# A change to a kernel

A Trainium2 kernel in raw Bass. Each change is traced through the code before it is run; then its result is given, and at the end why.

## The inputs

From the reference program:

~~~python
kernel_name = 'mk_recurrent_d1_jaxref_r4_5720d6'
~~~

The reference program's inputs, by name, type and shape:

~~~text
L0_attn_x: float32 [2, 2048, 256]
L0_attn_Ws: float32 [16, 256]
L0_attn_bs: float32 [16]
L0_attn_Wi: float32 [16, 256]
L0_attn_bi: float32 [16]
L0_attn_Wo: float32 [256, 16]
L0_attn_bo: float32 [256]
L0_attn_Wg: float32 [256, 256]
L0_attn_bg: float32 [256]
L0_attn_ln_w: float32 [256]
L0_attn_ln_b: float32 [256]
L0_attn_A: float32 [16, 16]
L0_ffn_input_ids: int32 [2, 128]
L0_ffn_gate_w: float32 [16, 256]
L0_ffn_gate_b: float32 [16]
L0_ffn_w13: float32 [16, 256, 256]
L0_ffn_w2: float32 [16, 256, 128]
L0_ffn_w13_s: float32 [256, 256]
L0_ffn_w2_s: float32 [256, 128]
~~~

## The kernel

This version passes the check below. Parts that the changes do not touch are left out, as marked.

~~~python
import concourse.bass as bass
from concourse import mybir
from contextlib import ExitStack
import numpy as np
PHASE_TILES = (12, 8, 12)
GROUP_TILES = (4, 4, 4, 8, 4, 4, 4)
# ... lines 7 to 13 stand in the diff
                        h_states):
    f32, f16, bf16, i32, u32 = (mybir.dt.float32, mybir.dt.float16, mybir.dt.bfloat16, mybir.dt.int32,
                                mybir.dt.uint32)
    ALU, ACT, AX = mybir.AluOpType, mybir.ActivationFunctionType, mybir.AxisListType
    P = 128
    T, D = x.shape
    KD = D // P
    NT = T // P
    E = router_wt.shape[2]
    N = rec_at.shape[0]
    F = w2t.shape[0]
    TOPK = 4
    ROUTE_SCALE = 2.5
    EPS = 1e-5
    BT = 4
    NB = NT // BT
    BW = BT * P
    G = P // N
    L = 16
    C = BW // L
    SEQS = 2
    XS, WS = 16.0, 64.0
    DESCALE = 1.0 / (XS * WS)
    GT = 2 * BT
    NG = NT // GT
# ... lines 39 to 49 stand in the diff
    FIRST_GROUPS = [g for g in range(NGRP) if GRP0[g] < TILE0[1]]
# ... lines 51 to 61 stand in the diff
    STAGES = 4
    SPLIT3 = ((0, 0), (0, 1), (1, 0))
    SLOTS = 3
    ORDER_E = (E, *range(E))
    RS = 2 * E
    NHALF = NT // 2
    HK = 3 * N + 3
    PASSES = T // SEQS // L - 1
    VL = 8
    ROOT_GUESS, ROOT_STEPS = float(0x5F3759DF), 3
    SCALE_STEPS = 6 + 3 * ROOT_STEPS
    X_RING, XN_RING = 4, 6
    XB_RING, YS_RING, AHEAD = 6, 5, 5
    XB_SHIFT = 2
    FT = 2
    NU = NT // FT
# ... lines 78 to 88 stand in the diff
            return ctx.enter_context(nc.sbuf_tensor(name, shape, dt))
        def sem(name):
            return ctx.enter_context(nc.semaphore(name))
        w_all = sb("w_all", [P, E, WE], f16)
        w_shared = sb("w_shared", [P, WE], f16)
        mix_sb = sb("mix_sb", [P, NT, D])
        sh_hT = sb("sh_hT", [P, 2, T], f16)
        xn_parts = sb("xn_parts", [P, XN_RING, BT, 2, D], f16)
        fin_flat = xn_parts[:, :, :, :, :].rearrange("p r b i d -> p (r b i d)").bitcast(f32)
        fin_y = fin_flat[:, 0:FIN_RING * FT * TOPK * D].rearrange("p (r n k d) -> p r n k d", r=FIN_RING, n=FT, k=TOPK)
        fin_sum = fin_y[:, :, :, 0, :]
        x_ring = sb("x_ring", [P, X_RING, BT, D])
        x_flat = x_ring[:, :, :, :].rearrange("p r b d -> p (r b d)")
        H_rows = x_flat[:, 0:T // 2].bitcast(f16)
        r_at = G * D
        u_sb = x_flat[:, r_at:r_at + BW].rearrange("p (c j) -> p c j", j=L)
        H = [x_flat[:, r_at + (1 + i) * BW:r_at + (2 + i) * BW].rearrange("p (c j) -> p c j", j=L) for i in range(2)]
        H_p = x_flat[:, r_at + 3 * BW:r_at + 4 * BW].bitcast(f16).rearrange("p (i c j) -> p i c j", i=2, j=L)
        u_tok = x_flat[:, r_at + BW:r_at + 2 * BW].rearrange("p (i g n) -> p i g n", i=BT, g=G)
# ... lines 108 to 111 left out
        xn_f = sb("xn_f", [P, 2, BT, D])
# ... lines 113 to 117 left out
        xT_at = [mix_sb[:, (b + 1) * BT:(b + 2) * BT, :].rearrange("p n d -> p (n d)") for b in range(NB - 1)]
        xT_at.append(y_ring[:, :, :, :].rearrange("p r b d -> p (r b d)")[:, 0:BT * D])
        xT = [v.bitcast(f16).rearrange("p (i k t) -> p i k t", i=2, k=KD) for v in xT_at]
        w_stage = sb("w_stage", [P, STAGES, WH])
# ... lines 122 to 127 left out
        scratch, at = mix_sb[:, NT - 6:NT, :].rearrange("p n d -> p (n d)"), [0]
# ... lines 129 to 141 left out
        stats = sb("stats", [P, NT, 6])
        mean_var = sb("mean_var", [P, NT, 2])
        var2 = sb("var2", [P, 2, NT])
        rstd2 = sb("rstd2", [P, 2, NT])
        newton = sb("newton", [P, 2, NT])
        xs_scale, xs_bias = sb("xs_scale", [P, NT]), sb("xs_bias", [P, NT])
        q_bias, z_ratio = sb("q_bias", [P, NT]), sb("z_ratio", [P, NT])
# ... lines 149 to 161 left out
        bias_in, bias_f = sb("bias_in", [1, D]), sb("bias_f", [1, D])
        bias_part = sb("bias_part", [1, 3, D], f16)
        outw_f, outw_c, outw_rows = sb("outw_f", [P, D]), sb("outw_c", [P, D], f16), sb("outw_rows", [P, D], f16)
        silu_first = sb("silu_first", [P, 1])
        start = [sb(f"start{i}", [P, C]) for i in range(2)]
        differ, differ_max, flag = sb("differ", [P, C]), sb("differ_max", [P, 1]), sb("flag", [1, 1], i32)
        scores = sb("scores", [P, NT, E])
        biased = sb("biased", [P, GT, E])
        top8, idx8 = sb("top8", [P, GT, 8]), sb("idx8", [P, GT, 8], u32)
        idx_h = sb("idx_h", [P, GT, TOPK], f16)
        iota_e, open_row = sb("iota_e", [P, E], f16), sb("open_row", [P, E])
        place = sb("place", [P, 2])
        chosen = sb("chosen", [P, NT, TOPK, E], f16)
        chosen_2 = sb("chosen_2", [P, GT, 2, E], f16)
        chosen_any = sb("chosen_any", [P, NT, E], f16)
        NREG = 3 + len(LAST_GROUPS)
        count_i, pages_i = sb("count_i", [P, 2, E], i32), sb("pages_i", [P, 2, E], i32)
        page_end = sb("page_end", [P, NREG, E])
        new_pages = [sb(f"new_pages{i}", [P, 2, E]) for i in range(2 + len(LAST_GROUPS))]
# ... lines 181 to 187 stand in the diff
        passed, passed_n = sb("passed", [P, NREG, E]), sb("passed_n", [P, 1])
        passed_h = sb("passed_h", [P, 1], f16)
        experts_i = sb("experts_i", [1, P], i32)
        slot_e, slot_jump = sb("slot_e", [P, GT, E]), sb("slot_jump", [P, 2, GT, E])
# ... lines 192 to 198 stand in the diff
        GATES = [GATE, bank[3]]
        RANK_BANK = [bank[3], bank[1], bank[7]]
        RANK_SETS = 3
        AT_COUNT, AT_EXPERTS = 192, 256
        EXPERT_BANK = [bank[3], bank[7], bank[7]]
        GU, HT, YP, SP = [bank[2], bank[3]], bank[4], bank[5], [bank[6], bank[7]]
        x_view = x.rearrange("(n p) d -> p n d", p=P)
        o_view = out.rearrange("(n p) d -> p n d", p=P)
        xs_view = x_slots.rearrange("(b p) w -> p b w", p=P)
        ys_view = y_slots.rearrange("(b p) d -> p b d", p=P)
        def routed(n, part, tiles=1):
            at_ = n % NHALF * RS
            v = ROUTE[n // NHALF][:, at_:at_ + tiles * RS].rearrange("p (n e) -> p n e", e=RS)
            return v[:, :, part * E:(part + 1) * E]
        SCAN = bank[6]
        def scan_cols(j):
            return SCAN[:, j * C:(j + 1) * C]
        def scan_count(p, j):
            return p * (L + 1) + j + 1
        def rank_cols(g):
            first = 0 if g == SECOND_GROUP else (g - (SECOND_GROUP + 1) * (g > SECOND_GROUP)) * BT * E
# ... lines 220 to 223 left out
        def expert_cols(t):
            first = KNOWN[t - 1] if t else 0
            return EXPERT_BANK[t][0:1, AT_EXPERTS:AT_EXPERTS + KNOWN[t] - first]
# ... lines 227 to 232 left out
        w_in = [sem(f"w_in{i}") for i in range(STAGES)]
        filled = [sem(f"filled{s}") for s in range(NPHASE)]
# ... lines 235 to 247 left out
        x_lo, xT_lo, choose_step, any_done, page_step, slot_step = (
            sem("x_lo"), sem("xT_lo"), sem("choose_step"), sem("any_done"), sem("page_step"), sem("slot_step"))
# ... lines 250 to 263 left out
        u_made, tanh_done, h_hi_state = sem("u_made"), sem("tanh_done"), sem("h_hi_state")
        pair_xT, pair_silu, pair_hi, pair_y = sem("pair_xT"), sem("pair_silu"), sem("pair_hi"), sem("pair_y")
        q_done, silu_done = sem("q_done"), sem("silu_done")
        x_t, logits, ranked, counted, experts_mm = (sem("x_t"), sem("logits"), sem("ranked"), sem("counted"),
                                                    sem("experts_mm"))
        sh_up_g, sh_up_u, gate_mm, u_t = sem("sh_up_g"), sem("sh_up_u"), sem("gate_mm"), sem("u_t")
        state_b_mm, gate_b_mm = sem("state_b_mm"), sem("gate_b_mm")
        scan_mm, flag_mm, mix_mm, sh_down = sem("scan_mm"), sem("flag_mm"), sem("mix_mm"), sem("sh_down")
        pair_t, pair_gu, pair_ht, pair_down = sem("pair_t"), sem("pair_gu"), sem("pair_ht"), sem("pair_down")
        fb_sum, fb_state, fb_next, fb_copied, fb_end_act, fb_end_dve = (
            sem(f"fb_{k}") for k in ("sum", "state", "next", "copied", "end_act", "end_dve"))
        def take(eng, s):
            eng.wait_ge(s, 1)
            eng.sem_inc(s, -1)
        def differs(eng):
            eng.wait_ge(flag_step, 3)
            return eng.value_load(flag[0:1, 0:1], min_val=0, max_val=P * C)
        U_SLOT = 4
        SILU, PRODUCT, ADD, STORE = 6, 7, 8, 11
# ... lines 283 to 297 stand in the diff
            for p in range(2):
                at_ = slot - SCAN0[p]
                if 0 <= at_ < 24 and at_ % 3 < 2:
                    return p, at_ // 3 * 2 + at_ % 3
            return None
        def unit_place(slot, offset):
            return UNIT_SLOT.get(slot - offset)
        def in_tail(c, offset):
            return c >= len(UNIT_PAIR) or SLOTS * UNIT_PAIR[c] + offset >= SLOTS * (NPAIR + 2)
        def tile_order(c):
            if c < NU - 1:
                return [(k, j) for k in range(TOPK) for j in range(FT)]
            return [(k, j) for j in range(FT) for k in range(TOPK)]
        def xb_at(n):
            return (n + XB_SHIFT) % XB_RING
        def under(n):
            first, width = xb_at(n) * PW // 2, PW // 2
            stages = range(first // WH, (first + width - 1) // WH + 1)
            return [max(w for w in range(E + 1) if w % STAGES == i) for i in stages]
# ... lines 317 to 320 left out
        def _(eng):
            def load_x(b):
                if b >= X_RING:
                    eng.wait_ge(x_normed, b - X_RING + 1)
                eng.dma_start(x_ring[:, b % X_RING, :, :], x_view[:, b * BT:(b + 1) * BT, :]).then_inc(x_in[b % X_RING], 16)
            def load_weights(n):
                e_idx, i = ORDER_E[n], n % STAGES
                if n >= STAGES:
                    eng.wait_ge(w_lo, n - STAGES + 1)
                eng.dma_start(w_stage[:, i, 0:WG], w13t[:, e_idx, :]).then_inc(w_in[i], 16)
                eng.dma_start(w_stage[:, i, WG:WH], w2t[:, e_idx, :]).then_inc(w_in[i], 16)
            def fill(s, first, end):
                rows = x_slots[first * P:end * P, :].rearrange("(p b) w -> p b w", p=P)
                eng.dma_start(rows, zero_h[:, None, :].to_broadcast([P, end - first, 2 * D])).then_inc(filled[s], 16)
            for b in range(X_RING):
                load_x(b)
            load_weights(0)
            eng.wait_ge(zeroed, 1)
            fill(0, 0, E)
            eng.wait_ge(zeroed, 5)
            for g in range(G):
                eng.dma_start(rec_bd[g * N:(g + 1) * N, g * N:(g + 1) * N], rec_at).then_inc(rec_in, 16)
            for n in range(1, STAGES):
                load_weights(n)
            for b in range(X_RING, NB):
# ... lines 346 to 355 stand in the diff
                    eng.wait_ge(w_lo, max(under(n)) + 1)
                if n >= XB_RING:
                    eng.wait_ge(pair_t, n - XB_RING + 1)
# ... lines 359 to 367 stand in the diff
                eng.wait_ge(pair_y, n + 1)
                eng.dma_start(ys_view[:, b:b + 2, :], y_ring[:, n % YS_RING, :, :]).then_inc(y_out[n % YS_RING], 16)
            def load_x_again(c):
                r = c % XF_RING
                if c >= XF_RING:
                    eng.wait_ge(summed, c - XF_RING + 1)
                eng.dma_start(x_fin[:, r, :, :], x_view[:, c * FT:(c + 1) * FT, :]).then_inc(xf_in[r], 16)
            def load_x_quiet(c):
                r = c % XM_RING
                if c == 0:
                    eng.wait_ge(h_lo_state, 1)
                if c >= XM_RING:
                    eng.wait_ge(mix_done, c - XM_RING + 1)
                eng.dma_start(x_m[:, r, :, :], x_view[:, c * FT:(c + 1) * FT, :]).then_inc(xm_in[r], 16)
            def store_states():
                eng.wait_ge(h_hi_state, 1)
                eng.wait_ge(h_lo_state, 1)
                eng.dma_start(h_states, H_p[:, :, :, :].rearrange("p i c j -> p (i c j)")).then_inc(h_stored, 16)
            def place_states():
                eng.wait_ge(h_stored, 16)
                eng.wait_ge(h_ones, 1)
                for row, i in enumerate((0, 1, 0)):
                    eng.dma_start(H_rows[row * N:(row + 1) * N, :].rearrange("n (g c) -> n g c", g=G),
                                  h_states.rearrange("(g n) (i c) -> i n g c", g=G, i=2)[i]).then_inc(h_placed, 16)
            def store_out(c):
                eng.wait_ge(summed, c + 1)
                eng.dma_start(o_view[:, c * FT:(c + 1) * FT, :], mix_sb[:, c * FT:(c + 1) * FT, :]).then_inc(stored, 16)
            def beside(slot):
                if slot == PARTS + 1:
                    store_states()
                if slot == STATES_SLOT:
                    place_states()
                if (c := mix_place(slot, -5)) is not None:
                    load_x_quiet(c)
                if (c := unit_place(slot, -6)) is not None:
                    load_x_again(c)
                if (c := unit_place(slot, STORE)) is not None:
                    store_out(c)
# ... lines 406 to 417 stand in the diff
                load_x_again(c)
                if in_tail(c - 1, STORE):
                    store_out(c - 1)
            for j in range(FT):
                n = (NU - 1) * FT + j
                eng.wait_ge(summed, NU + j)
                eng.dma_start(o_view[:, n, :], mix_sb[:, n, :]).then_inc(stored, 16)
            eng.wait_ge(stored, 16 * (NU - 1 + FT))
        @block.gpsimd
        def _(eng):
            for t in (zero_h[:, :], ident_h[:, :], ident_f[:, :], shift_f[:, :], rec_bd[:, :], zero_e[:, :]):
                eng.memset(t, 0.0).then_inc(zeroed, 1)
            for t in (ones_col[:, :], ones_h[:, :], before_h[:, :]):
                eng.memset(t, 1.0).then_inc(ones_set, 1)
            eng.iota(iota_e[:, :], pattern=[[1, E]], base=0, channel_multiplier=0,
                     allow_small_or_imprecise_dtypes=True).then_inc(iota_set, 1)
            eng.iota(open_row[:, :], pattern=[[P, E]], base=0, channel_multiplier=0,
                     allow_small_or_imprecise_dtypes=True).then_inc(iota_set, 1)
            eng.iota(place[:, :], pattern=[[KNOWN[1], 2]], base=E, channel_multiplier=1,
                     allow_small_or_imprecise_dtypes=True).then_inc(iota_set, 1)
            for j, (t, base) in enumerate(((ident_h, 0), (ident_f, 0), (shift_f, N))):
                eng.wait_ge(zeroed, j + 2)
                eng.affine_select(out=t[:, :], in_=t[:, :], compare_op=ALU.not_equal, fill=1.0, base=base,
                                  pattern=[[-1, P]], channel_multiplier=1).then_inc(diagonal, 1)
            eng.wait_ge(ones_set, 3)
            eng.affine_select(out=before_h[:, :], in_=before_h[:, :], compare_op=ALU.is_gt, fill=0.0, base=0,
                              pattern=[[1, P]], channel_multiplier=-1).then_inc(before_set, 1)
            eng.wait_ge(diagonal, 3)
            eng.memset(shift_f[:, P // SEQS:P // SEQS + N], 0.0).then_inc(shifted, 1)
            def slot_x(s):
                for n in range(TILE0[s], TILE0[s] + PHASE_TILES[s]):
# ... lines 449 to 455 stand in the diff
                            out=x_slots,
                            out_offset=bass.IndirectOffsetOnAxis(ap=slot_u[:, n * TOPK + k:n * TOPK + k + 1], axis=0),
                            in_=xn_parts[:, b % XN_RING, n % BT, :, :].rearrange("p i d -> p (i d)"),
                            in_offset=None).then_inc(x_slotted[b], 16)
            def gather_y(c):
                r = c % FIN_RING
                if c == 0 or READY_PAIR[c] > READY_PAIR[c - 1]:
                    for n in range(READY_PAIR[c] - YS_RING, READY_PAIR[c]):
                        eng.wait_ge(y_out[n % YS_RING], y_landed(n))
                if c == 0:
                    for b in range(NB):
                        eng.wait_ge(x_slotted[b], 16 * TOPK * BT)
                if c >= FIN_RING:
                    eng.wait_ge(product, c - FIN_RING + 1)
                for k, j in tile_order(c):
                    n = c * FT + j
                    eng.indirect_dma_start(
                        out=fin_y[:, r, j, k, :], out_offset=None, in_=y_slots[0:2 * READY_PAIR[c] * P, :],
                        in_offset=bass.IndirectOffsetOnAxis(ap=slot_u[:, n * TOPK + k:n * TOPK + k + 1], axis=0))\
                        .then_inc(y_last if c == NU - 1 and j == 0 else y_in[r][k], 16)
# ... lines 476 to 480 left out
            for c in range(NU):
                gather_y(c)
        @block.tensor
        def _(eng):
# ... lines 485 to 489 left out
            def x_transpose_part(b, part):
                s, made, taken = b % XN_RING, (x_hi, x_lo)[part], (xT_hi, xT_lo)[part]
                eng.wait_ge(made, b + 1)
                if b == NB - 1 and part == 1:
                    eng.wait_ge(slots_made, SECOND_GROUP + 1)
                    eng.wait_ge(page_step, PAGE0[SECOND_GROUP] + 17)
                if b:
                    eng.wait_ge(taken, b)
                transposed(part, lambda j: xn_parts[:, s, j % BT, part, (j // BT) * P:(j // BT + 1) * P], 2 * BT, x_t)
# ... lines 499 to 501 left out
            def route_batch(b):
# ... lines 503 to 507 left out
                for i in range(BT):
                    n = b * BT + i
# ... lines 510 to 514 left out
            def rank(g):
# ... lines 516 to 518 left out
                if g == SECOND_GROUP:
                    eng.wait_ge(xT_lo, NB - 1)
                if g == LAST_GROUPS[0]:
                    eng.wait_ge(u_made, 1)
                elif g in LAST_GROUPS:
                    eng.wait_ge(slots_made, g)
                    eng.wait_ge(page_step, PAGE0[g])
# ... lines 526 to 528 left out
                for n in range(t0) if g < SECOND_GROUP else ():
# ... lines 530 to 536 left out
            def count(i):
                first, last = ((0, TILE0[1] - 1) if i == 0 else
                               (GRP0[SECOND_GROUP + i - 1], GRP0[SECOND_GROUP + i - 1] + GROUP_TILES[SECOND_GROUP + i - 1] - 1))
# ... lines 540 to 542 left out
            def experts(t):
                first = KNOWN[t - 1] if t else 0
                at_ = first if t < 2 else 0
                eng.wait_ge(passed_step, 3 * t + 3)
                if t == 1:
                    eng.wait_ge(slots_made, LAST_GROUPS[0] + 1)
                    eng.wait_ge(page_step, PAGE0[LAST_GROUPS[1]])
                if t == 2:
                    eng.wait_ge(slots_made, NGRP)
                eng.matmul(expert_cols(t), passed_h[:, :], ident_h[:, at_:at_ + KNOWN[t] - first], start=True,
                           stop=True).then_inc(experts_mm, 1)
# ... lines 554 to 589 left out
                for half, bk, signal in ((0, SG, sh_up_g), (1, SU, sh_up_u)):
                    steps = [(k, px, pw) for k in range(KD) for px, pw in SPLIT3]
                    for j, (k, px, pw) in enumerate(steps):
                        at_w = pw * WH + (2 * k + half) * F
                        mm = eng.matmul(bk[:, :], w_shared[:, at_w:at_w + F], xT[b][:, px, k, :], start=j == 0,
                                        stop=j == len(steps) - 1)
                    mm.then_inc(signal, 1)
            eng.wait_ge(diagonal, 1)
            x_transpose(0)
            x_transpose_part(1, 0)
            eng.wait_ge(router_split, 2)
            eng.wait_ge(state_step, KD + 4)
            route_batch(0)
            x_transpose_part(1, 1)
            route_batch(1)
            x_transpose(2)
            route_batch(2)
            eng.wait_ge(before_set, 1)
            for g in FIRST_GROUPS:
# ... lines 609 to 615 stand in the diff
                shared_up(b)
                if b == SECOND_AT:
# ... lines 618 to 623 stand in the diff
                    gates(b, 1)
            expert_value = {}
            def load_experts(b0):
                t = min(t for t in range(NPHASE) if b0 < E + KNOWN[t])
                eng.wait_ge(experts_step, t + 1)
                at_ = b0 - E
                values = nc.values_load_multi_w_load_instructions(
                    expert_of[0:1, at_:at_ + VL], engines=[eng.engine], min_val=0, max_val=E - 1,
                    skip_runtime_bounds_check_because="a count of at most E experts, clamped to E - 1 on the chip")[1]
                for i, v in enumerate(values):
                    expert_value[b0 + i] = v
            def weights_of(b, first, end):
                if b < E:
                    return w_all[:, b, first:end]
                return w_all[:, bass.ds(expert_value[b], 1), first:end]
            def pair_x(n):
                eng.wait_ge(xb_in[n % XB_RING], 16 * (n // XB_RING + 1))
                if n >= 2:
                    eng.wait_ge(pair_xT, n - 1)
# ... lines 643 to 685 left out
            def u_transpose():
# ... lines 687 to 689 left out
                for i in range(BT):
# ... lines 691 to 740 left out
            def shared_down(c):
                if c == 0:
                    eng.wait_ge(slots_made, NGRP)
                    eng.wait_ge(page_step, PAGE0[LAST_GROUPS[-1]] + 8)
# ... lines 745 to 755 left out
            def beside(slot):
                if slot == 1:
                    u_transpose()
                if slot in RANK_SLOT:
                    rank(RANK_SLOT[slot])
                    count(RANK_SLOT[slot] - SECOND_GROUP + 1)
                if slot in EXPERT_SLOT:
                    experts(EXPERT_SLOT[slot])
# ... lines 764 to 793 left out
            for c in range(len(UNIT_PAIR), NU):
                shared_down(c)
        @block.vector
        def _(eng):
            def norm_stats(b):
                eng.wait_ge(x_in[b % X_RING], 16 * (b // X_RING + 1))
                for n in range(b * BT, (b + 1) * BT):
                    eng.bn_stats(stats[:, n, :], x_ring[:, b % X_RING, n % BT, :]).then_inc(bn_done, 1)
                for n in range(b * BT, (b + 1) * BT):
                    eng.wait_ge(bn_done, n + 1)
                    eng.bn_aggr(mean_var[:, n, :], stats[:, n, :]).then_inc(bn_agg, 1)
            def norm_scale(g):
# ... lines 806 to 811 left out
                eng.tensor_scalar(t.bitcast(i32), var2[:, :, r].bitcast(i32), 1, None,
                                  ALU.arith_shift_right).then_inc(scale_step, 1)
                eng.wait_ge(scale_step, base + 3)
                eng.tensor_scalar(y.bitcast(i32), t.bitcast(i32), -1.0, ROOT_GUESS, ALU.mult, ALU.add).then_inc(scale_step, 1)
# ... lines 816 to 844 left out
            def choose_scores(g):
                nt, at_ = GROUP_TILES[g], GRP_STEPS[g]
                r = slice(GRP0[g], GRP0[g] + nt)
                eng.wait_ge(scored, (GRP0[g] + nt - 1) // BT + 1)
# ... lines 849 to 886 left out
            def pages_first():
# ... lines 888 to 896 left out
                eng.tensor_tensor_scan(end, f, zero_e[:, :], float(E), ALU.add, ALU.add).then_inc(page_step, 1)
                eng.tensor_scalar(full_rows[:, :], f, float(P), None, ALU.mult).then_inc(page_step, 1)
                eng.wait_ge(page_step, 5)
                eng.scalar_tensor_tensor(out=jump_0[:, :], in0=end, scalar=-float(P), in1=open_row[:, :], op0=ALU.mult,
                                         op1=ALU.add).then_inc(page_step, 1)
                eng.scalar_tensor_tensor(out=first_row[:, :], in0=end, scalar=float(P), in1=full_rows[:, :], op0=ALU.mult,
                                         op1=ALU.subtract).then_inc(page_step, 1)
            def room_first():
                eng.wait_ge(page_step, 7)
                eng.scalar_tensor_tensor(out=room[0][:, :], in0=full_rows[:, :], scalar=float(P), in1=count_cols(0),
                                         op0=ALU.add, op1=ALU.subtract).then_inc(page_step, 1)
                eng.wait_ge(page_step, 8)
                eng.scalar_tensor_tensor(out=row_at[0][:, :], in0=open_row[:, :], scalar=float(P), in1=room[0][:, :],
                                         op0=ALU.add, op1=ALU.subtract).then_inc(page_step, 1)
            def pages_second():
                base, both = PAGE0[SECOND_GROUP], new_pages[1]
                full, touched = both[:, 0, :], both[:, 1, :]
# ... lines 914 to 916 left out
                eng.tensor_tensor(over[:, :], count_cols(1), room[0][:, :], ALU.subtract).then_inc(page_step, 1)
                eng.wait_ge(page_step, base + 1)
                eng.tensor_scalar(count_i[:, 0, :], over[:, :], 0.0, 0.0, ALU.add, ALU.max).then_inc(page_step, 1)
                eng.tensor_scalar(count_i[:, 1, :], over[:, :], float(P - 1), 0.0, ALU.add, ALU.max).then_inc(page_step, 1)
                eng.wait_ge(page_step, base + 3)
                eng.tensor_scalar(pages_i[:, :, :], count_i[:, :, :], 7, None, ALU.arith_shift_right).then_inc(page_step, 1)
                eng.wait_ge(page_step, base + 4)
                eng.tensor_copy(both[:, :, :], pages_i[:, :, :]).then_inc(page_step, 1)
                eng.wait_ge(page_step, base + 5)
                eng.tensor_tensor(part[:, :], touched, full, ALU.subtract).then_inc(page_step, 1)
                eng.tensor_tensor_scan(end_full, full, zero_e[:, :], page_end[:, 0, E - 1:E], ALU.add, ALU.add)\
                    .then_inc(page_step, 1)
                eng.scalar_tensor_tensor(out=room_2[:, :], in0=full, scalar=float(P), in1=room[0][:, :], op0=ALU.mult,
                                         op1=ALU.add).then_inc(page_step, 1)
                eng.wait_ge(page_step, base + 8)
                eng.tensor_tensor_scan(end_part, part[:, :], zero_e[:, :], page_end[:, 1, E - 1:E], ALU.add, ALU.add)\
                    .then_inc(page_step, 1)
                eng.tensor_tensor(start_1[:, :], end_full, full, ALU.subtract).then_inc(page_step, 1)
                eng.wait_ge(page_step, base + 10)
                eng.scalar_tensor_tensor(out=jump_1[:, :], in0=start_1[:, :], scalar=float(P), in1=room[0][:, :],
                                         op0=ALU.mult, op1=ALU.subtract).then_inc(page_step, 1)
                eng.tensor_tensor(jump_2[:, :], end_part, part[:, :], ALU.subtract).then_inc(page_step, 1)
                eng.wait_ge(page_step, base + 12)
                eng.tensor_tensor(jump_1[:, :], jump_1[:, :], row_at[0][:, :], ALU.subtract).then_inc(page_step, 1)
# ... lines 941 to 958 stand in the diff
                eng.wait_ge(counted, i + 2)
                eng.wait_ge(page_step, base)
                eng.tensor_tensor(over[:, :], count_cols(i + 1), room[i][:, :], ALU.subtract).then_inc(page_step, 1)
                eng.wait_ge(page_step, base + 1)
                eng.tensor_scalar(count_i[:, 0, :], over[:, :], float(P - 1), 0.0, ALU.add, ALU.max).then_inc(page_step, 1)
                eng.wait_ge(page_step, base + 2)
                eng.tensor_scalar(pages_i[:, 0, :], count_i[:, 0, :], 7, None, ALU.arith_shift_right).then_inc(page_step, 1)
                eng.wait_ge(page_step, base + 3)
                eng.tensor_copy(new_pages[i + 1][:, 0, :], pages_i[:, 0, :]).then_inc(page_step, 1)
            def pages_placed(g):
                i, base = g - SECOND_GROUP, PAGE0[g]
                new, end = new_pages[i + 1][:, 0, :], page_end[:, i + 2, :]
                eng.wait_ge(page_step, base + 4)
                eng.tensor_tensor_scan(end, new, zero_e[:, :], page_end[:, i + 1, E - 1:E], ALU.add, ALU.add)\
                    .then_inc(page_step, 1)
                eng.wait_ge(page_step, base + 5)
                eng.tensor_tensor(start_1[:, :], end, new, ALU.subtract).then_inc(page_step, 1)
                eng.wait_ge(page_step, base + 6)
                eng.scalar_tensor_tensor(out=jump_1[:, :], in0=start_1[:, :], scalar=float(P), in1=room[i][:, :],
# ... lines 978 to 980 left out
            def room_left(g):
                i, base = g - SECOND_GROUP, PAGE0[g]
                new = new_pages[i + 1][:, 0, :]
                eng.wait_ge(page_step, base + 8)
                eng.tensor_tensor(left[:, :], row_at[i][:, :], count_cols(i + 1), ALU.add).then_inc(page_step, 1)
                eng.scalar_tensor_tensor(out=room[i + 1][:, :], in0=new, scalar=float(P), in1=over[:, :], op0=ALU.mult,
# ... lines 987 to 990 left out
                eng.tensor_tensor(row_at[i + 1][:, :], left[:, :], moved[:, :], ALU.add).then_inc(page_step, 1)
            def route_slots(g):
                nt, base = GROUP_TILES[g], SLOT0[g]
                phase = phase_of_group[g]
                start_, limit, jump = ((first_row, full_rows, jump_0) if phase == 0 else
                                       (row_at[g - SECOND_GROUP], room[g - SECOND_GROUP], jump_1))
# ... lines 997 to 1000 left out
                eng.wait_ge(page_step, 7 if phase == 0 else PAGE0[g] + (15 if phase == 1 else 8))
# ... lines 1002 to 1017 left out
            def route_rows(g):
# ... lines 1019 to 1026 left out
                eng.tensor_copy(slot_u[:, t0 * TOPK:(t0 + nt) * TOPK].bitcast(i32), slot_f[:, 0:nt * TOPK])\
                    .then_inc(slots_made, 1)
            def pages_passed(t):
                n_reg = (1, 2, NREG)[t]
                at_ = place[:, t // 2:t // 2 + 1]
                eng.wait_ge(page_step, (4, PAGE0[SECOND_GROUP] + 7, PAGE0[LAST_GROUPS[-1]] + 5)[t])
# ... lines 1033 to 1039 left out
            def page_experts(t):
                first, end = (KNOWN[t - 1] if t else 0), KNOWN[t]
                ints = experts_i[:, 0:end - first]
                eng.wait_ge(experts_mm, t + 1)
                eng.tensor_copy(ints, expert_cols(t)).then_inc(passed_int, 1)
                eng.wait_ge(passed_int, t + 1)
                eng.tensor_scalar(expert_of[:, first:end], ints, E - 1, None, ALU.bitwise_and).then_inc(experts_step, 1)
            def weights_low(n):
                e_idx, st = ORDER_E[n], w_stage[:, n % STAGES, :]
                dst = w_shared[:, :] if e_idx == E else w_all[:, e_idx, :]
                eng.wait_ge(w_hi, n + 1)
                eng.scalar_tensor_tensor(out=dst[:, WH:WE], in0=st, scalar=WS, in1=dst[:, 0:WH], op0=ALU.mult,
                                         op1=ALU.subtract).then_inc(w_lo, 1)
# ... lines 1053 to 1121 left out
            def gates(b, half):
# ... lines 1123 to 1127 left out
                for i2 in range(2):
                    n = b * BT + half * 2 + i2
# ... lines 1130 to 1133 left out
            def u_ratio(h):
# ... lines 1135 to 1138 left out
                eng.tensor_tensor(u_tok[:, :, g0:g1, :].rearrange("p i g n -> p g i n"),
                                  routed(h * NHALF, 1, NHALF).rearrange("p (g i) n -> p g i n", i=BT),
                                  z_ratio[:, h * NHALF:(h + 1) * NHALF].rearrange("p (g i) -> p g i", i=BT)[:, :, :, None]
                                  .to_broadcast([P, G // 2, BT, N]), ALU.mult).then_inc(u_scaled, 1)
# ... lines 1143 to 1153 left out
            x_low(0)
            norm_scale(1)
            x_transposed(0)
            x_low(1)
            choose_scores(0)
            x_transposed(1)
            x_low(2)
            choose_largest(0)
            choose_index(0)
            choose_marks(0)
            choose(1)
            choose(2)
            gate_bias_rows()
            weights_low(0)
            pages_first()
            for g in FIRST_GROUPS:
                route_slots(g)
                route_rows(g)
            room_first()
# ... lines 1173 to 1179 stand in the diff
                if b == 0:
                    norm_stats(4)
                    norm_stats(5)
                    norm_scale(2)
                if b == 1:
                    norm_stats(6)
                shared_hidden(b)
                if b in LOW_AT:
                    x_low(LOW_AT[b])
# ... lines 1189 to 1202 stand in the diff
                if b == 1:
# ... lines 1204 to 1214 stand in the diff
            u_ratio(1)
            def pick_weights(i):
                r = slice(i * GT, (i + 1) * GT)
                if i:
                    eng.wait_ge(weights_step, 2 * i)
                eng.tensor_tensor(picked[:, :, :, :], chosen[:, r, :, :],
                                  scores[:, r, None, :].to_broadcast([P, GT, TOPK, E]), ALU.mult).then_inc(weights_step, 1)
                eng.wait_ge(weights_step, 2 * i + 1)
                eng.tensor_reduce(topk_w[:, r, :].rearrange("p n k -> p (n k)"),
                                  picked[:, :, :, :].rearrange("p n k e -> p (n k) e"), AX.X,
                                  ALU.add).then_inc(weights_step, 1)
            def route_weights():
                eng.wait_ge(weights_step, 8)
                eng.tensor_reduce(norm[:, :], topk_w[:, :, :], AX.X, ALU.add).then_inc(weights_step, 1)
                eng.wait_ge(weights_step, 9)
                eng.reciprocal(norm[:, :], norm[:, :]).then_inc(weights_step, 1)
                eng.wait_ge(weights_step, 10)
                eng.tensor_tensor(topk_w[:, :, :], topk_w[:, :, :], norm[:, :, None].to_broadcast([P, NT, TOPK]),
                                  ALU.mult).then_inc(weights_step, 1)
# ... lines 1234 to 1313 left out
            LAST = NU - 1
# ... lines 1315 to 1326 left out
            def multiply_last(j):
                tile = mix_sb[:, LAST * FT + j, :]
                eng.wait_ge(silu_done, LAST + 1 + j)
                eng.wait_ge(mix_done, NU)
# ... lines 1331 to 1346 left out
            def beside(slot):
# ... lines 1348 to 1371 left out
                for t, first in PASSED_SLOT.items():
                    if slot == first:
                        pages_passed(t)
                    if slot == first + 4:
                        page_experts(t)
# ... lines 1377 to 1412 left out
            for c in range(len(UNIT_PAIR) - 1, NU - 1):
# ... lines 1414 to 1434 left out
        def _(eng):
# ... lines 1436 to 1449 left out
            def x_norm_values(b):
# ... lines 1451 to 1453 left out
                for i in range(BT):
                    n = b * BT + i
# ... lines 1456 to 1458 left out
            def x_high(b):
                eng.wait_ge(x_normed, b + 1)
                if b >= XN_RING:
                    eng.wait_ge(x_slotted[b - XN_RING], 16 * TOPK * BT)
# ... lines 1463 to 1479 left out
            def route_batch(b):
                eng.wait_ge(logits, b + 1)
                eng.activation(scores[:, b * BT:(b + 1) * BT, :], routed(b * BT, 0, BT), ACT.Tanh,
                               scale=0.5 * DESCALE).then_inc(scored, 1)
            def weights_high(n):
                e_idx, i = ORDER_E[n], n % STAGES
                dst = w_shared[:, :] if e_idx == E else w_all[:, e_idx, :]
                eng.wait_ge(w_in[i], 32 * (n // STAGES + 1))
# ... lines 1488 to 1496 left out
            def gates(b, half):
                n = b * BT + half * 2
# ... lines 1499 to 1619 left out
            for c in range(len(UNIT_PAIR) - 1, NU - 1):
                if in_tail(c, SILU):
                    silu(c)
            for j in range(FT):
                s = fin_sum[:, (NU - 1) % FIN_RING, j, :]
                eng.wait_ge(combined, TOPK * (FT * (NU - 1) + j + 1))
                eng.activation(s, s, ACT.Silu, scale=1.0 / WS).then_inc(silu_done, 1)
def kernel(**inputs):
# ... lines 1628 to 1630 left out
    P = 128
# ... lines 1632 to 1660 left out
    x_slots = nc.dram_tensor("x_slots", (PAGES * P, 2 * D), mybir.dt.float16, kind="Internal").ap()
    y_slots = nc.dram_tensor("y_slots", (PAGES * P, D), mybir.dt.float32, kind="Internal").ap()
# ... lines 1663 to 1666 left out
~~~

## The check

Each version is built for the chip and then run in the instruction-level simulator with its race detector on. The run must end, and the outputs must be finite and agree with the reference within bounds. A version can fail by a data race, a semaphore race, a deadlock, NaN or inf, wrong values, a read of memory that it has not written, or a refusal by the build. The simulator fills memory that was never written with NaN and refuses most reads of bytes that still belong to an earlier tile.

## Change 1, to the kernel above

~~~diff
--- before.py
+++ after.py
@@ -7,7 +7,9 @@
 EXPERTS, CHOICES, TILES = 16, 4, 32
 FULL_FIRST = PHASE_TILES[0] * CHOICES - EXPERTS + 1
 FULL_SECOND = (PHASE_TILES[0] + PHASE_TILES[1]) * CHOICES - 2 * EXPERTS + 1
-MAIN_PAGES = TILES * CHOICES
+CLOSED = EXPERTS - CHOICES
+MAIN_PAGES = TILES * CHOICES + CLOSED
+EXPERT_TABLE = 144
 PAGES = MAIN_PAGES + EXPERTS
 def recurrent_gated_moe(nc: bass.Bass, x, w13t, w2t, router_wt, router_b, gate_wt, gate_b_row, state_wt, input_wt,
                         state_b, input_b, rec_at, out_wt, out_b_row, ln_w, ln_b, out, x_slots, y_slots,
@@ -39,11 +41,14 @@
     NPHASE = len(PHASE_TILES)
     TILE0 = [sum(PHASE_TILES[:s]) for s in range(NPHASE)]
     PHASE_BATCHES = [range(TILE0[s] // BT, (TILE0[s] + PHASE_TILES[s]) // BT) for s in range(NPHASE)]
-    KNOWN = [FULL_FIRST // 8 * 8, FULL_SECOND // 8 * 8, MAIN_PAGES]
-    OPEN_AT = KNOWN[1]
+    KNOWN = [FULL_FIRST // 8 * 8, FULL_SECOND // 8 * 8, EXPERT_TABLE]
+    OPEN_AT = KNOWN[0]
     PAIRS = [*range(E, E + OPEN_AT, 2), *range(0, E, 2), *range(E + OPEN_AT, PAGES, 2)]
     NPAIR = len(PAIRS)
-    PHASE_PAIR = [0, KNOWN[0] // 2, KNOWN[1] // 2]
+    PHASE_PAIR = [0, KNOWN[0] // 2, (KNOWN[1] + E) // 2]
+    FILL_PIECES = (((0, E),),
+                   ((E + 48, E + 56), (E + 56, E + 64), (E + 64, E + 72), (E + 72, E + 80)),
+                   ((E + 80, E + 88), (E + 88, E + 96), (E + 96, E + 118), (E + 118, PAGES)))
     NGRP = len(GROUP_TILES)
     GRP0 = [sum(GROUP_TILES[:g]) for g in range(NGRP)]
     GRP_STEPS = [sum(5 + 2 * n for n in GROUP_TILES[:g]) for g in range(NGRP)]
@@ -51,11 +56,12 @@
     SECOND_GROUP = len(FIRST_GROUPS)
     LAST_GROUPS = list(range(SECOND_GROUP + 1, NGRP))
     phase_of_group = {g: 0 if g < SECOND_GROUP else 1 if g == SECOND_GROUP else 2 for g in range(NGRP)}
-    PAGE0 = {g: 9 if g == SECOND_GROUP else 30 + 12 * (g - SECOND_GROUP - 1) for g in (SECOND_GROUP, *LAST_GROUPS)}
+    PAGE0 = {g: 9 if g == SECOND_GROUP else 31 + 12 * (g - SECOND_GROUP - 1) for g in (SECOND_GROUP, *LAST_GROUPS)}
     SLOT_STEPS = [9 if g == SECOND_GROUP else 6 for g in range(NGRP)]
     SLOT0 = [sum(SLOT_STEPS[:g]) for g in range(NGRP)]
-    READY_PAIR = [PHASE_PAIR[2] + EXPERTS // 2 if (c + 1) * 2 <= TILE0[1] else
-                  EXPERTS // 2 + CHOICES * max(TILE0[2], BT * -(-(c + 1) * 2 // BT)) // 2 for c in range(NT // 2)]
+    READY_PAIR = [PHASE_PAIR[2] if (c + 1) * 2 <= TILE0[1] else
+                  (EXPERTS + CHOICES * TILE0[2]) // 2 if (c + 1) * 2 <= TILE0[2] else
+                  (EXPERTS + CLOSED + CHOICES * BT * -(-(c + 1) * 2 // BT)) // 2 for c in range(NT // 2)]
     WG, W2 = KD * 2 * F, D
     WH = WG + W2
     WE = 2 * WH
@@ -78,11 +84,10 @@
     FIN_RING = 3
     XF_RING = 2
     XM_RING = 2
-    PIECES = 6
     NORM_AT = {0: 4, 1: 5, 2: 6, 4: 7}
     LOW_AT = {0: 3, 1: 4, 2: 5, 3: 6, 5: 7}
     TURN_AT = {1: 3, 2: 4, 3: 5, 4: 6, 6: 7}
-    SECOND_AT = 5
+    SECOND_AT = 4
     ctx = ExitStack()
     with ctx:
         def sb(name, shape, dt=f32):
@@ -181,7 +186,7 @@
         room = [sb(f"room{i}", [P, E]) for i in range(2 + len(LAST_GROUPS))]
         row_at = [sb(f"row_at{i}", [P, E]) for i in range(2 + len(LAST_GROUPS))]
         full_rows, first_row, jump_0 = sb("full_rows", [P, E]), sb("first_row", [P, E]), sb("jump_0", [P, E])
-        over, left = sb("over", [P, E]), sb("left", [P, E])
+        over, left, past_room = sb("over", [P, E]), sb("left", [P, E]), sb("past_room", [P, E])
         part, room_2 = sb("part", [P, E]), sb("room_2", [P, E])
         start_1, jump_1, jump_2 = sb("start_1", [P, E]), sb("jump_1", [P, E]), sb("jump_2", [P, E])
         moved, moved_2 = sb("moved", [P, E]), sb("moved_2", [P, E])
@@ -192,7 +197,7 @@
         picked = sb("picked", [P, GT, TOPK, E])
         slot_f = sb("slot_f", [P, GT * TOPK])
         slot_u = sb("slot_u", [P, NT * TOPK], u32)
-        expert_of = sb("expert_of", [1, MAIN_PAGES], i32)
+        expert_of = sb("expert_of", [1, EXPERT_TABLE], i32)
         topk_w, norm = sb("topk_w", [P, NT, TOPK]), sb("norm", [P, NT])
         bank = [ctx.enter_context(nc.psum_tensor(f"bank{i}", [P, 512], f32)) for i in range(8)]
         TP, ROUTE, SG, SU, GATE = [bank[0], bank[1]], [bank[2], bank[6]], bank[4], bank[5], bank[7]
@@ -283,15 +288,15 @@
         SCAN0 = [U_SLOT + 4, U_SLOT + 4 + 25]
         OUT_SLOT = 43
         CHECK, FALLBACK, PARTS = U_SLOT + 55, U_SLOT + 59, U_SLOT + 60
-        UNIT_PAIR = tuple(41 + 3 * c for c in range(11))
-        STATES_SLOT = 86
+        UNIT_PAIR = tuple(40 + 10 * c // 3 for c in range(12))
+        STATES_SLOT = 92
         RANK_SLOT = {6: 4, 21: 5, 36: 6}
         EXPERT_SLOT = {17: 1, 46: 2}
         CHOOSE_SLOT = {5: 13, 6: 28}
         PAGE_SLOT = {4: 8, 5: 23, 6: 38}
         PASSED_SLOT = {1: 15, 2: 44}
         UNIT_SLOT = {SLOTS * p: c for c, p in enumerate(UNIT_PAIR)}
-        MIX_SLOT = {93 + 6 * c: c for c in range(NU)}
+        MIX_SLOT = {99 + 6 * c: c for c in range(NU)}
         def mix_place(slot, offset):
             return MIX_SLOT.get(slot - offset)
         def scan_place(slot):
@@ -346,10 +351,10 @@
                 load_x(b)
             for n in range(STAGES, E + 1):
                 load_weights(n)
-                if STAGES < n <= STAGES + PIECES:
-                    fill(1, E + KNOWN[1] + 8 * (n - STAGES - 1), E + KNOWN[1] + 8 * (n - STAGES))
-            for first in (E + 96, E + 112):
-                fill(2, first, first + 16)
+                if STAGES < n <= STAGES + len(FILL_PIECES[1]):
+                    fill(1, *FILL_PIECES[1][n - STAGES - 1])
+            for piece in FILL_PIECES[2]:
+                fill(2, *piece)
             def load_blocks(n):
                 b = PAIRS[n]
                 if n < XB_RING:
@@ -359,9 +364,11 @@
                 if n in PHASE_PAIR:
                     for batch in PHASE_BATCHES[PHASE_PAIR.index(n)]:
                         eng.wait_ge(x_slotted[batch], 16 * TOPK * BT)
+                if n == PHASE_PAIR[1]:
+                    eng.wait_ge(filled[0], 16)
                 if n == PHASE_PAIR[2]:
-                    for s, times in ((0, 1), (1, PIECES), (2, 2)):
-                        eng.wait_ge(filled[s], 16 * times)
+                    for s in (1, 2):
+                        eng.wait_ge(filled[s], 16 * len(FILL_PIECES[s]))
                 eng.dma_start(x_blk[:, xb_at(n), :, :], xs_view[:, b:b + 2, :]).then_inc(xb_in[n % XB_RING], 16)
             def store_y(n):
                 b = PAIRS[n]
@@ -406,12 +413,12 @@
             for n in range(AHEAD):
                 load_blocks(n)
             for n in range(NPAIR + 2):
+                if n >= 3:
+                    store_y(n - 3)
                 if n + AHEAD < NPAIR:
                     load_blocks(n + AHEAD)
                 beside(SLOTS * n)
                 beside(SLOTS * n + 1)
-                if n >= 3:
-                    store_y(n - 3)
                 beside(SLOTS * n + 2)
             store_y(NPAIR - 1)
             for c in range(len(UNIT_PAIR), NU):
@@ -449,7 +456,7 @@
                     if n in GRP0:
                         eng.wait_ge(slots_made, GRP0.index(n) + 1)
                     if n == TILE0[s]:
-                        eng.wait_ge(filled[s], 16 * (1, PIECES, 2)[s])
+                        eng.wait_ge(filled[s], 16 * len(FILL_PIECES[s]))
                     b = n // BT
                     for k in range(TOPK):
                         eng.indirect_dma_start(
@@ -609,7 +616,6 @@
                 rank(g)
             count(0)
             bias_products()
-            experts(0)
             for b in range(NB):
                 if b in TURN_AT:
                     x_transpose(TURN_AT[b])
@@ -618,6 +624,8 @@
                     rank(SECOND_GROUP)
                     count(1)
                 gates(b, 0)
+                if b == 0:
+                    experts(0)
                 if b in TURN_AT:
                     route_batch(TURN_AT[b])
                 if b < NB - 1:
@@ -941,18 +949,19 @@
                 eng.tensor_tensor(jump_2[:, :], jump_2[:, :], end_full, ALU.subtract).then_inc(page_step, 1)
                 eng.wait_ge(page_step, base + 14)
                 eng.tensor_scalar(jump_2[:, :], jump_2[:, :], float(P), None, ALU.mult).then_inc(page_step, 1)
+                eng.tensor_scalar(past_room[:, :], over[:, :], 0.0, None, ALU.max).then_inc(page_step, 1)
             def room_second():
                 base, touched = PAGE0[SECOND_GROUP], new_pages[1][:, 1, :]
-                eng.wait_ge(page_step, base + 15)
+                eng.wait_ge(page_step, base + 16)
                 eng.tensor_tensor(left[:, :], row_at[0][:, :], count_cols(1), ALU.add).then_inc(page_step, 1)
-                eng.scalar_tensor_tensor(out=room[1][:, :], in0=touched, scalar=float(P), in1=over[:, :], op0=ALU.mult,
+                eng.scalar_tensor_tensor(out=room[1][:, :], in0=touched, scalar=float(P), in1=past_room[:, :], op0=ALU.mult,
                                          op1=ALU.subtract).then_inc(page_step, 1)
                 eng.scalar_tensor_tensor(out=moved[:, :], in0=touched, scalar=0.0, in1=jump_1[:, :], op0=ALU.is_gt,
                                          op1=ALU.mult).then_inc(page_step, 1)
                 eng.tensor_tensor(moved_2[:, :], part[:, :], jump_2[:, :], ALU.mult).then_inc(page_step, 1)
-                eng.wait_ge(page_step, base + 19)
+                eng.wait_ge(page_step, base + 20)
                 eng.tensor_tensor(left[:, :], left[:, :], moved[:, :], ALU.add).then_inc(page_step, 1)
-                eng.wait_ge(page_step, base + 20)
+                eng.wait_ge(page_step, base + 21)
                 eng.tensor_tensor(row_at[1][:, :], left[:, :], moved_2[:, :], ALU.add).then_inc(page_step, 1)
             def pages_over(g):
                 i, base = g - SECOND_GROUP, PAGE0[g]
@@ -1173,7 +1182,6 @@
             pages_passed(0)
             norm_ratio(0)
             norm_ratio(1)
-            page_experts(0)
             gate_weights()
             state_bias_sum()
             for b in range(NB):
@@ -1189,14 +1197,16 @@
                 if b == NB - 1:
                     u_ratio(0)
                 gates(b, 0)
+                if b == 0:
+                    page_experts(0)
                 shared_low(b)
-                weights_low(2 * b + 1)
-                weights_low(2 * b + 2)
                 if b == SECOND_AT:
                     pages_second()
                     route_slots(SECOND_GROUP)
                     route_rows(SECOND_GROUP)
                     room_second()
+                weights_low(2 * b + 1)
+                weights_low(2 * b + 2)
                 gates(b, 1)
                 if b == 0:
                     norm_ratio(2)
@@ -1204,11 +1214,11 @@
                     norm_stats(7)
                     norm_scale(3)
                     norm_ratio(3)
-                if b == 3:
+                if b == 2:
                     choose_scores(3)
                     choose_largest(3)
                     choose_index(3)
-                if b == 4:
+                if b == 3:
                     choose_marks(3)
                 if b == 6:
                     choose(4)
~~~

### Trace

1. Hunks in order:
- Constants: `CLOSED` = 12, `MAIN_PAGES` 128→140, `EXPERT_TABLE` = 144, `PAGES` 144→156.
- `KNOWN` = [32, 48, 144], `OPEN_AT` 48→32, `PHASE_PAIR` = [0, 16, 32], new `FILL_PIECES`.
- `PAGE0` of the last groups 30→31; new `READY_PAIR`.
- `PIECES` removed, `SECOND_AT` 5→4; new SBUF `past_room`; `expert_of` 144 wide.
- `UNIT_PAIR`, `STATES_SLOT`, `MIX_SLOT` moved.
- Sync: fill pieces, `filled` waits, `store_y` before `load_blocks`. GpSimd: `filled` count.
- PE: `experts(0)` moved into b=0 after `gates(0, 0)`.
- Vector: `past_room` instruction, `room_second` counts, `page_experts(0)` moved, `weights_low` after the second-group block, `choose_*(3)` one batch earlier.

2. Page order. `PAIRS` is pages 16..47 (16 pairs), 0..15 (8), 48..155 (54), so `NPAIR` = 78. Pairs 0..31 cover pages 0..63, and pair n≥24 holds page 48+2(n-24): pair 47 ends at 95, pair 77 at 155. `READY_PAIR` gives 32 for c=0..5, 48 for c=6..9, 62 for c=10,11, 70, then 78. The slice `y_slots[0:2 * READY_PAIR[c] * P]` is therefore exactly the stored pages.

3. Are pages 0..15 final when pair 16 loads them, while third-phase scatters may still run? The old `room[1]` kept `-over` for an unfilled open page. Now `past_room` is max(over, 0); with over ≤ 0, `touched` is (over+127 clipped)>>7 = 0, so room[1] = 0. Every row of such an expert in the first third-phase group then passes the limit and takes the jump to a new page; rows of later groups go on in a page so opened or jump to a new page themselves. With over > 0, `past_room` equals `over`, as before. The open pages are closed, and the load waits on `x_slotted` of batches 3 and 4 plus `filled[0]`.

4. Are pages 48..63 full by then? After 80 tile-choices each expert keeps fewer than 256 rows outside full pages, so at least 49 full pages exist: pages 16..64. First-phase full pages number 33..48, so pages 16..47 are full for pairs 0..15. That holds.

5. Does 140 main pages suffice? Waste beyond 128 is below one page per closed expert. In phase two k unclosed experts take at most 8 tiles each and closed ones at most 1: 7k ≥ 16, so k ≥ 3 and at most 13 are closed. The total is below 141, so at most 140. The same strict bound fits the per-batch `READY_PAIR`.

6. Fills: phase 1 covers 64..95 in four pieces, phase 2 covers 96..155 in four (8, 8, 22, 22). Second-phase pages stay at or below 95, since pages beyond the open ones number at most 79. The waits `16 * len(FILL_PIECES[s])` = 64 match four DMAs each. Fill 1 is issued after `load_weights(5..8)`, whose `w_lo` needs reach weights_low(4) at Vector b=1. Fill 2 follows `load_weights(16)`, needing `w_lo` 13, reached at b=5. No circle with the second-group block at b=4.

7. Expert table. `experts(2)` spans 48..143, 96 columns at bank[7] columns 256..351 and `ident_h[:, 0:96]`; `experts_i` has 128. The last `load_experts` has b0=152, so entries 136..143 are inside the 48..143 written by `page_experts(2)`. Growth in SBUF is 64 bytes for each of two tensors.

8. Step counts. `pages_second` now ends at base+16; `room_second` adds left 17, room 18, moved 19, moved_2 20, left 21, row_at 22. Waits of 16, 20 and 21 match, and 9+22 = 31 matches `PAGE0`. `route_slots` waits base+15, which is the jump_2 multiply; it uses neither `past_room` nor anything later.

9. PE's last transpose waits `PAGE0[SECOND_GROUP] + 17`. Formerly `left`, the last reader of `count_cols(1)`, was step 16; now it is exactly 17. Step 18 reads `past_room` in SBUF where step 17 of the old order read `over`. The wait still covers the last bank[1] reader, with no slack left.

10. `past_room` is a legal fp32 `tensor_scalar`, SBUF to SBUF. Its input `over` was waited at base+1; its reader waits base+16. `pages_over` rewrites `over` only after 31.

11. `SECOND_AT` = 4: PE `rank` waits `xT_lo` ≥ 7. `TURN_AT[4]` = 6, so seven batches have been transposed by then on the same queue, and bank[1] is next transposed into at b=6. Could the copy of batch 6 come only after Vector's `gates(4, 0)`, which PE has not issued? The lines that increment `xT_lo` in the loop are left out. The printed Vector loop has only `shared_hidden(4)` ahead of `gates(4, 0)` at b=4; a copy there, or on ScalarE, passes. This remains open.

12. `choose_scores(3)` at Vector b=2 waits `scored` ≥ (19//4)+1 = 5. PE issues `route_batch(TURN_AT[2])` = batch 4 between `gates(2, 0)` and `gates(2, 1)`, so the logits precede. ScalarE's call site is left out. `choose_marks(3)` at b=3 precedes PE's rank at b=4.

13. `experts(0)` writes bank[3] columns 256..287, between `gates(0, 0)` and `gates(0, 1)`. It waits `passed_step` ≥ 3, after Vector's earlier reads of bank[3] ranks and counts in `room_first`. Vector meets `page_experts(0)` after its `gates(0, 0)`, matching PE's order, so no cycle. Does `gates(0, 1)`, which `GATES` suggests writes bank[3], wait for `page_experts(0)`? Formerly `gate_weights()` followed that read on Vector and could have ordered it; now it precedes. The waits in PE `gates` are left out, so a direct wait may close it, or a bank[3] race may exist. The Trainium skill's PSUM page makes unsynchronised PE writes and Vector reads of one bank and quadrant a collision.

14. Sync order: `store_y(n-3)` needs `pair_y` ≥ n-2, while blocks through n+4 are already issued, so PE can reach that pair without `load_blocks(n+5)`. No cycle.

15. Unit slots: pairs 40, 43, 46, 50, …, 76. Unit 11 stores at slot 228+11 = 239, the last of 80×3. `in_tail(11, STORE)` is false, so the tail skips it: stored once. Unit 6 at pair 60 needs 48 pairs, unit 10 at 73 needs 62. Mix slots 99..189 stay ahead of units 120+; states at 92 precede the first quiet load at 94.

16. Weighing: page arithmetic, fills, counters and tail all close. The riskiest new access is `experts(0)` in bank[3] before `gates(0, 1)`; its issue order is printed, and `page_experts(0)` follows it through `experts_mm`, but the guard of the next write is unseen. The second risk is `xT_lo` at b=4. No printed line shows a fault, so the forecast is a pass, with a race the likeliest alternative.

Verdict before the run: it passes the check (chance of passing: 69 in 100).

### Result

The version passed the check. It also gave the right result on a Trainium2 chip.

## Why change 1 passed

A near version deadlocked:

~~~text
DeadlockException: Deadlock detected!
simulate(): machine quiescent with 10 timeline(s) still parked — deadlock:
  Core 0: DVE waits for PE, PE waits for DVE.
  The program has branches, so an instruction said to be still to come may never run.
  Core 0: DVE is stuck at I-11263 (TensorCopy, kernel.py:1053): experts_mm (Sem231) is 0 and must be >= 1. PE I-1659 (Matmult, kernel.py:559) would add 1, but comes 13 instructions after I-1645, where PE is stuck; 2 more instructions would add to it.
[cut]
~~~

From that version to this one:

~~~diff
--- before.py
+++ after.py
@@ -1183,5 +1183,4 @@
             norm_ratio(0)
             norm_ratio(1)
-            page_experts(0)
             gate_weights()
             state_bias_sum()
@@ -1199,4 +1198,6 @@
                     u_ratio(0)
                 gates(b, 0)
+                if b == 0:
+                    page_experts(0)
                 shared_low(b)
                 if b == SECOND_AT:
~~~

The riskiest move is `experts(0)` on PE, from before the batch loop to just after `gates(0, 0)`. Its consumer on Vector is `page_experts(0)`, which opens with `eng.wait_ge(experts_mm, t + 1)`. Each engine executes its own stream in order, so that wait must not stand ahead of Vector work that PE needs before reaching `experts(0)`.

Here it stands behind Vector's own `gates(b, 0)`, under `if b == 0:`, so the two streams meet in the same order.

The near version differs only there. It kept `page_experts(0)` between `norm_ratio(1)` and `gate_weights()`. Its message shows Vector at a TensorCopy with `experts_mm` at 0, which fits `eng.tensor_copy(ints, expert_cols(t))`. PE I-1659, which would add the 1, comes 13 instructions after I-1645, where PE is itself stuck, and the message says PE waits for DVE. What I-1645 waits for is cut. Likely it is a result of `gate_weights()`, `state_bias_sum()` or the b=0 work, all of which followed the blocked wait.

The deciding rule, that a wait must not precede work its own signaller needs, comes from the message and the printed order. The diff between the two versions confirms it.

The trace in hindsight. The forecast was right. Step 13 decided it: `page_experts(0)` after Vector's `gates(0, 0)`, "matching PE's order, so no cycle". The near version's deadlock confirms that this order matters. Recounted: 78 pairs, `READY_PAIR` 32, 48, 62, 70, 78, `room_second` waits 16, 20, 21, `PAGE0` 31, 96 expert columns, last slot 239. Step 11 (who copies batch 6 before `xT_lo` reaches 7), step 12 (ScalarE's call site) and step 13's bank[3] doubt rested on left-out lines. The passing run shows no deadlock from the first two and no race reported on bank[3]. The guard inside PE `gates` remains unprinted. The last step ranked bank[3] above the cross-engine order that the near version broke.

To carry over. When a producer is moved later in one engine's stream, check that the consumer's wait on another engine moves behind all the work the producer's engine needs to get there.
